# A change to a kernel

A Trainium2 kernel in raw Bass. Each change is traced through the code before it is run; then its result is given, and at the end why.

## The inputs

The reference program's inputs, by name, type and shape:

~~~text
x: float32 [8, 128, 512]
ctx_4096: float32 [8, 128, 512]
mask_BxSxS2_bk0: bool [8, 128, 128]
mask_BxSxS2_ff0: float32 [8, 128, 128]
L0_xattn_position_bias: float32 [32, 128, 128]
L0_xattn_ln_weight: float32 [512]
L0_xattn_w_q: float32 [4096, 512]
L0_xattn_w_k: float32 [4096, 512]
L0_xattn_w_v: float32 [4096, 512]
L0_xattn_w_out: float32 [512, 4096]
L0_ffn_W_org: float32 [512, 512]
L0_ffn_lora_down: float32 [8, 512, 64]
L0_ffn_lora_up: float32 [8, 64, 512]
L0_ffn_lora_keys: float32 [8, 128]
L0_ffn_Wq: float32 [128, 512]
L1_xattn_Wq: float32 [512, 512]
L1_xattn_Wk: float32 [512, 128]
L1_xattn_Wv: float32 [512, 128]
L1_xattn_Wo: float32 [512, 512]
L1_ffn_Wq: float32 [64, 512]
L1_ffn_Wr: float32 [48, 64]
L1_ffn_aux_keys: float32 [128, 64]
L1_ffn_aux_values: float32 [128, 512]
L1_ffn_Wvd: float32 [32, 512]
L1_ffn_Wvu: float32 [512, 32]
L1_ffn_Wu1: float32 [128, 512]
L1_ffn_bu1: float32 [128]
L1_ffn_Wu2: float32 [1, 128]
L1_ffn_bu2: float32 [1]
L1_ffn_gate_w1: float32 []
L1_ffn_gate_bias: float32 []
L1_ffn_log_rel: float32 [128]
L2_xattn_conv_w: float32 [1, 2, 7]
L2_xattn_bn_gamma: float32 [1]
L2_xattn_bn_beta: float32 [1]
L2_ffn_W_base: float32 [512, 512]
L2_ffn_b_base: float32 [512]
L2_ffn_W_router: float32 [8, 512]
L2_ffn_lora_A: float32 [8, 16, 512]
L2_ffn_lora_B: float32 [8, 512, 16]
L3_xattn_wq: float32 [512, 4096]
L3_xattn_wk: float32 [512, 1024]
L3_xattn_wv: float32 [512, 1024]
L3_xattn_wo: float32 [4096, 512]
L3_ffn_route_w: float32 [8, 512]
L3_ffn_A: float32 [8, 16, 512]
L3_ffn_Bw: float32 [8, 512, 16]
~~~

## The kernel

This version passes the check below. Parts that the changes do not touch are left out, as marked.

~~~python
import numpy as np
import concourse.bass as bass
from concourse import mybir
from contextlib import ExitStack
F32 = mybir.dt.float32
F32R = mybir.dt.float32r
U8 = mybir.dt.uint8
BF16 = mybir.dt.bfloat16
ALU = mybir.AluOpType
ACT = mybir.ActivationFunctionType
AX = mybir.AxisListType
P = 128
B = 8
D = 512
DC = D // P
T = B * P
BH = B // 2
HALF = BH * P
EPS = 1e-5
MASKED = -1e30
FLOOR = -1e29
def wait(eng, sem, value):
    if not (isinstance(value, int) and value <= 0):
        eng.wait_ge(sem, value)
def product(pe, out, lhs, rhs, start, stop):
    if len(lhs) == 1:
        return pe.matmul(out, lhs[0], rhs[0], start=start, stop=stop)
    pe.matmul(out, lhs[0], rhs[0], start=start, stop=False)
    pe.matmul(out, lhs[0], rhs[1], start=False, stop=False)
    return pe.matmul(out, lhs[1], rhs[0], start=False, stop=stop)
def as_f32(ap):
    return ap.bitcast(F32)
# ... lines 33 to 40 left out
        self.mv = self.sb(ctx, "mv", [P, B, 2])
        self.var_eps = self.sb(ctx, "var_eps", [P, B])
# ... lines 43 to 46 left out
        self.psum = ctx.enter_context(nc.psum_tensor("bank", [P, 8, 512], F32))
        self.bank = [self.psum[:, n, :] for n in range(8)]
# ... lines 49 to 51 left out
        self.var_done = self.sem("var_done")
        self.rstd_done = self.sem("rstd_done")
        self.xn_done = self.sem("xn_done")
        self.xt_full = self.sem("xt_full")
        self.xt_copied = self.sem("xt_copied")
        self.xt_even, self.xt_odd = self.sem("xt_even"), self.sem("xt_odd")
        self.xt_hi = self.sem("xt_hi")
# ... lines 59 to 69 left out
    def sb(self, ctx, name, shape, dt=F32):
        return ctx.enter_context(self.nc.sbuf_tensor(name, shape, dt))
    def pair(self, ctx, name, shape):
        return (self.sb(ctx, name + "_hi", shape, F32R), self.sb(ctx, name + "_lo", shape, F32R))
    def sem(self, name):
        handle = self.nc.alloc_semaphore(name=name)
        self.held.append(handle)
        return handle
# ... lines 78 to 82 left out
def norm_stage(core, xn, xt, loads, act_first=None, pool_then=None, act_then=None, dve_then=None, banks=B,
               pe_first=None, pe_then=None):
# ... lines 85 to 162 left out
class Handover:
    def __init__(self, core, sem, xn, xt, bank_of, split=True):
        self.core, self.xn, self.xt, self.bank_of = core, xn, xt, bank_of
# ... lines 166 to 170 left out
        core = self.core
# ... lines 172 to 177 left out
        core = self.core
# ... lines 179 to 182 left out
        core = self.core
# ... lines 184 to 191 left out
    def scale(self, act, b):
        core = self.core
# ... lines 194 to 196 left out
        act.activation(self.xn[:, b % self.ring, :], core.x[:, b, :], ACT.Identity, bias=self.shift[:, b:b + 1],
                       scale=core.rstd[:, b:b + 1]).then_inc(core.xn_done, 1)
    def turn(self, pe, b):
        core = self.core
# ... lines 201 to 206 left out
        core = self.core
# ... lines 208 to 213 left out
        core = self.core
# ... lines 215 to 218 left out
L0_BLOCKS = 7
CRUCIAL = 76
OTHERS = P - CRUCIAL
ROUNDS, REST = OTHERS // 8, OTHERS % 8
# ... lines 223 to 226 left out
class L0Ffn:
# ... lines 228 to 230 left out
        self.core, self.dram, self.E, self.R, self.EC = core, dram, E, R, EC
        sb = lambda name, shape, dt=F32: core.sb(ctx, "l0f_" + name, shape, dt)
        sem = lambda name: core.sem("l0f_" + name)
        pair = lambda name, shape: core.pair(ctx, "l0f_" + name, shape)
        sb("kv_place", [P, 2, DC * 2 * P])
        self.xt = pair("xt", [P, DC, T])
# ... lines 237 to 240 left out
        self.top, self.total, self.inv, self.exps = sb("top", [B, 1]), sb("total", [B, 1]), sb("inv", [B, 1]), sb("exps", [B, E])
# ... lines 242 to 257 left out
        self.ring_full, self.ring_drained = sem("ring_full"), sem("ring_drained")
# ... lines 259 to 267 left out
        _, w, first, chunks, _ = self.pieces[n]
        return w[s][:, first:first + chunks, :]
    def load(self, sp, n):
        name, w, first, chunks, width = self.pieces[n]
# ... lines 272 to 288 left out
    def scalar(self, act):
        E = self.E
        scale = 1.0 / float(np.sqrt(P))
# ... lines 292 to 300 left out
    def tensor(self, pe, turn_x, added, first_added):
        core, bank, xt, h, ring = self.core, self.core.bank, self.xt, self.h, self.RING
# ... lines 303 to 341 left out
        for b in range(B):
# ... lines 343 to 348 left out
                pe.wait_ge(self.ring_drained, 8)
            for j in range(self.EC):
# ... lines 351 to 357 stand in the diff
        for half in range(2):
            dve.wait_ge(self.query_full, half + 1)
# ... lines 360 to 365 left out
        dve.tensor_scalar(self.top[:, :], self.top[:, :], -scale, None, ALU.mult).then_inc(self.top_done, 1)
        dve.wait_ge(self.exp_done, 1)
        dve.reciprocal(self.inv[:, :], self.total[:, :]).then_inc(self.inv_done, 1)
# ... lines 369 to 375 left out
        for n in range(8):
            j, half = n // 2, n % 2
            dve.wait_ge(self.ring_full, n + 1)
# ... lines 379 to 383 left out
            for y in range(BH):
                b = half * BH + y
                last = dve.scalar_tensor_tensor(
                    h[1][:, j, b * P:(b + 1) * P], bank[ring[n % 4]][:, y * P:(y + 1) * P], coef_t[:, j, b:b + 1],
                    as_f32(h[0][:, j, b * P:(b + 1) * P]), ALU.mult, ALU.subtract)
            last.then_inc(self.ring_drained, 1)
        for b in range(B):
            dve.wait_ge(self.ring_full, 8 + b + 1)
# ... lines 392 to 397 stand in the diff
    core.powers += 1
    with ExitStack() as ctx:
        sb = lambda name, shape, dt=F32: core.sb(ctx, "l0x_" + name, shape, dt)
        pair = lambda name, shape: core.pair(ctx, "l0x_" + name, shape)
        sem = lambda name: core.sem("l0x_" + name)
# ... lines 403 to 405 left out
        xs = pair("xs", [P, L0_BLOCKS, 2, HALF])
        with ExitStack() as early:
            lnw, mask_u8 = core.sb(early, "l0x_lnw", [P, D]), core.sb(early, "l0x_mask_u8", [P, B, P], U8)
        w_q = pair("w_q", [P, L0_BLOCKS, 2, P])
        raw_q = sb("raw_q", [P, 2, DC, P])
        raw_k, raw_v = [sb("raw_k0", [P, DC, P]), sb("raw_k1", [P, DC, P])], sb("raw_v", [P, DC, 2 * P])
        v = sb("v", [P, B, 2 * P])
        w_k = [pair("w_k0", [P, DC, P]), pair("w_k1", [P, DC, P])]
        w_v = pair("w_v", [P, DC, 2 * P])
        q, k = sb("q", [P, 2, T]), sb("k", [P, T])
        comb, neg = sb("comb", [P, B, P]), sb("neg", [P, B, P], BF16)
# ... lines 417 to 419 left out
        with ExitStack() as early:
            x_sum = core.sb(early, "l0x_x_sum", [P, 4, 2, HALF])
        raw_o, w_o = sb("raw_o", [P, 2, D]), pair("w_o", [P, 2, D])
        probs_t = sb("probs_t", [P, B, P])
        bias = sb("bias", [P, 2, P])
# ... lines 425 to 427 left out
        with ExitStack() as early:
            ctx_raw = core.sb(early, "l0x_ctx_raw", [P, DC, T])
# ... lines 430 to 441 stand in the diff
        o_loaded, o_hi, o_ready = sem("o_loaded"), sem("o_hi"), sem("o_ready")
# ... lines 443 to 449 stand in the diff
        scores_full, scores_read, top_ready = sem("scores_full"), sem("scores_read"), sem("top_ready")
        exp_done, inv_done, probs_ready = sem("exp_done"), sem("inv_done"), sem("probs_ready")
# ... lines 452 to 454 left out
        N = L0_HEADS // 2
# ... lines 456 to 459 left out
        def at(p, what):
            if isinstance(p, int) and p == 0 and what == "k_odd":
                return 10
            return PER * p - 2 + ITEM[what]
# ... lines 464 to 467 left out
        def pairs(body, eng):
            body(0, True, False)
            with eng.Fori(1, N - 1) as p:
                body(p, False, False)
            body(N - 1, False, True)
# ... lines 473 to 483 stand in the diff
                    sp.dma_start(raw_k[j][:, :, :], dram["L0_k"][2 * i + j, :, :, :]).then_inc(k_loaded[j], 16)
                def load_bias(i, j):
                    wait(sp, comb_ready, 2 * i + j - 1)
                    sp.dma_start(bias[:, j, :], dram["L0_xattn_position_bias"][2 * i + j, :, :]
# ... lines 488 to 491 left out
                def load_o(i):
                    wait(sp, o_ready, i)
                    sp.dma_start(raw_o[:, :, :], dram["L0_o"][i, :, :, :]).then_inc(o_loaded, 16)
                def load_work(i):
                    wait(sp, ranked, i)
                    sp.dma_start(work[:, :, :], dram["ctx_rank"][i, :, :, :]).then_inc(work_loaded, 16)
                load_k(0, 0)
# ... lines 499 to 531 stand in the diff
                ffn.load(sp, 0)
                sp.wait_ge(k_ready[0], N)
                sp.wait_ge(k_ready[1], N)
                ffn.load(sp, 1)
                sp.wait_ge(v_ready, N)
# ... lines 537 to 539 left out
            def _(pool):
                flat = lambda t: t[:, :, :].rearrange("p a b -> p (a b)")
                def split_low(i, raw, w, hi, ready):
                    pool.wait_ge(hi, i + 1)
                    pool.tensor_tensor(flat(w[1]), flat(raw), as_f32(flat(w[0])), ALU.subtract).then_inc(ready, 1)
                def combine(i, j):
                    pool.wait_ge(bias_loaded[j], 16 * (i + 1))
                    wait(pool, scores_read, 2 * (2 * i + j))
                    pool.tensor_tensor(comb[:, :, :], neg[:, :, :], bias[:, j:j + 1, :].to_broadcast([P, B, P]),
                                       ALU.add).then_inc(comb_ready, 1)
# ... lines 550 to 556 stand in the diff
                    pool.tensor_tensor(s2, s1, a11, ALU.subtract).then_inc(q_step, 1)
                    pool.wait_ge(q_step, 4 * i - 1)
                    pool.tensor_tensor(s4, a12, s2, ALU.subtract).then_inc(q_step, 1)
                def low_queries(i):
                    pool.wait_ge(q_hi, i)
                    pool.tensor_tensor(w_q[1][:, 0:4, :, :], raw_q[:, :, :, :].rearrange("p j (c e) m -> p (j c) e m", e=2),
                                       as_f32(w_q[0][:, 0:4, :, :]), ALU.subtract)
                    pool.tensor_tensor(w_q[1][:, 4:7, :, :], w_sum[:, :, :, :], as_f32(w_q[0][:, 4:7, :, :]), ALU.subtract
                                       ).then_inc(q_ready, 1)
# ... lines 566 to 572 left out
                for half in range(2):
# ... lines 574 to 578 left out
                    for b in range(half * BH, (half + 1) * BH):
# ... lines 580 to 608 stand in the diff
                    else:
                        combine(p + 1, 0)
# ... lines 611 to 616 stand in the diff
                pairs(period, pool)
# ... lines 618 to 621 left out
            def _(pe):
                def project_k(item, back, bk, j, n):
# ... lines 624 to 628 left out
                    mm.then_inc(ring_full, 1)
                def value_bank(item, back, bk, m):
                    wait(pe, ring_drained, item - back + 1)
                    for b in (2 * m, 2 * m + 1):
                        for c in range(DC):
                            mm = product(pe, bank[bk][:, (b % 2) * 2 * P:(b % 2 + 1) * 2 * P],
                                         [cin[s][:, c, b * P:(b + 1) * P] for s in range(2)],
                                         [w_v[s][:, c, :] for s in range(2)], c == 0, c == DC - 1)
                    mm.then_inc(ring_full, 1)
# ... lines 638 to 644 stand in the diff
                    pe.wait_ge(ring_drained, item - back + 1)
                    for c in range(2):
                        mm = product(pe, bank[bk][:, :], [w_q[s][:, w, c, :] for s in range(2)],
                                     [xs[s][:, x_n, c, :] for s in range(2)], c == 0, c == 1)
                    mm.then_inc(ring_full, 1)
                def transpose_x(b):
                    pe.wait_ge(core.xn_done, b + 1)
                    wait(pe, core.xt_copied, b - BH + 1)
# ... lines 653 to 655 left out
                    mm.then_inc(core.xt_full, 1)
# ... lines 657 to 681 left out
                def project_out(i, item):
                    pe.wait_ge(o_ready, i + 1)
                    pe.wait_ge(h_drained, 4 * i + 4)
                    for b in range(B):
# ... lines 686 to 689 left out
                        mm.then_inc(ring_full, 1)
                pe.wait_ge(k_ready[0], 1)
                for c in range(DC):
                    pe.wait_ge(ctx_lo, c + 1)
                    for n in range(2):
# ... lines 695 to 697 left out
                        if c == DC - 1:
                            mm.then_inc(ring_full, 1)
# ... lines 700 to 704 left out
                    transpose_x(b)
# ... lines 706 to 712 stand in the diff
                transpose_x(7)
                pe.wait_ge(core.xt_copied, B)
                plain_query(7, 4, 3, 0, 1)
                def period(p, first, last):
# ... lines 717 to 723 left out
                    pe.wait_ge(k_ready[1], p + 1)
# ... lines 725 to 734 left out
                    transpose_probs(h, 0)
# ... lines 736 to 755 stand in the diff
                            mm = pe.matmul(bank[last_bank(b)][:, :], heads[s][:, j, b * P:(b + 1) * P], w_o[t][:, j, :],
# ... lines 757 to 759 left out
                pe.wait_ge(o_ready, N)
# ... lines 761 to 769 left out
                def last_out(b):
# ... lines 771 to 774 left out
                    out_of_head(b, 1).then_inc(ring_full, 1)
                def turn_x(b):
                    if 2 <= b < 6:
                        pe.wait_ge(ring_drained, ADDED + b)
                    if b >= 6:
                        pe.wait_ge(core.xt_copied, B + b - 5)
# ... lines 781 to 791 left out
            def _(act):
# ... lines 793 to 798 left out
                def split_high(i, raw, w, loaded, hi, free):
                    act.wait_ge(loaded, 16 * (i + 1))
                    wait(act, ring_full, free)
                    act.activation(w[0][:, :, :], raw[:, :, :], ACT.Copy).then_inc(hi, 1)
                def high_queries(i, free):
                    act.wait_ge(q_step, 4 * i)
                    wait(act, ring_full, free)
                    act.activation(w_q[0][:, 0:4, :, :], raw_q[:, :, :, :].rearrange("p j (c e) m -> p (j c) e m", e=2), ACT.Copy)
                    act.activation(w_q[0][:, 4:7, :, :], w_sum[:, :, :, :], ACT.Copy).then_inc(q_hi, 1)
# ... lines 808 to 811 left out
                def heads_high(h, j):
                    for half in range(2):
                        act.wait_ge(h_full, 2 * h + half + 1)
                        act.activation(heads[0][:, j, half * HALF:(half + 1) * HALF], bank[6 + half][:, :], ACT.Copy
                                       ).then_inc(h_hi, 1)
# ... lines 817 to 834 stand in the diff
                    act.activation(cin[0][:, c, :], ctx_raw[:, c, :], ACT.Copy).then_inc(ctx_hi, 1)
                split_high(0, raw_v, w_v, v_loaded, v_hi, 0)
# ... lines 837 to 877 stand in the diff
                norm = ffn.norm
                norm.scale(act, 0)
                norm.scale(act, 1)
# ... lines 881 to 896 left out
            def _(dve):
                def add_bias(h, j):
# ... lines 899 to 908 left out
                    dve.tensor_reduce(top[:, :], probs[j][:, :, :], AX.X, ALU.max, negate=True).then_inc(top_ready, 1)
# ... lines 910 to 916 left out
                def drain(item, bk, dst):
                    dve.wait_ge(ring_full, item + 1)
                    dve.tensor_copy(dst, bank[bk][:, :].rearrange("p (b n) -> p b n", b=dst.shape[1])
                                    if len(dst.shape) == 3 else bank[bk][:, :]).then_inc(ring_drained, 1)
# ... lines 921 to 926 left out
                q00, q01, q10, q11 = (q[:, j, n * HALF:(n + 1) * HALF] for j in range(2) for n in range(2))
# ... lines 928 to 942 left out
                def rank_start(i):
                    dve.wait_ge(work_loaded, 16 * (i + 1))
                    dve.tensor_scalar(work[:, :, :], work[:, :, :], -1.0, None, ALU.mult).then_inc(rank_step, 1)
# ... lines 946 to 948 left out
                def rank_round(i, r):
                    now = steps_before(i, r) + 1
                    rank_settle(now)
                    for n in range(TPT):
                        dve.max(top8[:, n, :], work[:, n, :]).then_inc(rank_step, 1)
                    rank_settle(now + TPT)
                    if r == ROUNDS:
                        for n in range(TPT):
                            dve.memset(top8[:, n, REST:8], TAKEN).then_inc(rank_step, 1)
                        now += TPT
                        rank_settle(now + TPT)
                    for n in range(TPT):
                        dve.match_replace(work[:, n, :], top8[:, n, :], work[:, n, :], TAKEN).then_inc(rank_step, 1)
                def rank_end(i):
                    dve.wait_ge(rank_step, steps_before(i + 1, 0))
                    dve.tensor_scalar(core.crucial[:, bass.ds(TPT * i, TPT), :], work[:, :, ::-1], TAKEN, None,
                                      ALU.not_equal).then_inc(ranked, 1)
                dve.wait_ge(k_hi[0], 1)
                dve.tensor_tensor(w_k[0][1][:, :, :], raw_k[0][:, :, :], as_f32(w_k[0][0][:, :, :]), ALU.subtract
                                  ).then_inc(k_ready[0], 1)
                for c in range(DC):
                    dve.wait_ge(ctx_hi, c + 1)
                    dve.tensor_tensor(cin[1][:, c, :], ctx_raw[:, c, :], as_f32(cin[0][:, c, :]), ALU.subtract
                                      ).then_inc(ctx_lo, 1)
                for half in range(2):
# ... lines 974 to 978 left out
                    for b in range(half * BH, (half + 1) * BH):
                        dve.bn_aggr(core.mv[:, b, :], core.stats[:, b, :]).then_inc(core.mv_done, 1)
# ... lines 981 to 983 left out
                    if half == 0:
                        for n in range(2):
                            drain(n, n, half_of(k, n))
# ... lines 987 to 1020 stand in the diff
                    if not first:
# ... lines 1022 to 1033 stand in the diff
                    add_block(at(p, "p2"), 2, q00, q00)
                    drain(at(p, "k_even0"), 0, half_of(k, 0))
                    add_block(at(p, "p3"), 3, q11, q01)
                    dve.wait_ge(ring_full, at(p, "p7") + 1)
                    dve.tensor_tensor(q10, q10, bank[1][:, :], ALU.add)
                    add_block(at(p, "p7"), 1, q11, q11)
                    drain(at(p, "k_even1"), 2, half_of(k, 1))
                    add_block(at(p, "p4"), 0, q10, q10)
                OUT_BANKS = (2, 0, 3, 1)
# ... lines 1043 to 1073 stand in the diff
                    copy_probs(LAST - 1)
                    for half in range(2):
# ... lines 1076 to 1082 left out
                def add_last(b):
                    dve.wait_ge(ring_full, OUT_LAST + b + 1)
# ... lines 1085 to 1096 left out
                add_last(5)
                add_last(6)
# ... lines 1099 to 1105 stand in the diff
    KV, G, HD = L1_GROUPS, L1_QUERIES, L1_DIM
    ROWS, COLS = 64, 32
# ... lines 1108 to 1114 left out
    with ExitStack() as ctx:
        sb = lambda name, shape, dt=F32: core.sb(ctx, "l1x_" + name, shape, dt)
        pair = lambda name, shape: core.pair(ctx, "l1x_" + name, shape)
        sem = lambda name: core.sem("l1x_" + name)
# ... lines 1119 to 1121 left out
        w_o = pair("w_o", [P, G, D])
# ... lines 1123 to 1127 left out
        probs = [sb(f"probs{n}", [P, KV, P]) for n in range(2)]
        ot, inv = sb("ot", [P, 2, G, P]), sb("inv", [P, G * KV])
        a, at = sb("a", [P, G, KV, HD]), pair("at", [P, G, P])
# ... lines 1131 to 1138 left out
        xt_hi, q_full, q_hi, q_done = sem("xt_hi"), sem("q_full"), sem("q_hi"), sem("q_done")
# ... lines 1140 to 1149 left out
        with nc.Block() as block:
# ... lines 1151 to 1165 left out
            def _(pool):
# ... lines 1167 to 1178 left out
                def split_low(n, w):
                    pool.wait_ge(w_hi, n + 1)
                    pool.tensor_tensor(w[1][:, :, :], raw[:, :, :], as_f32(w[0][:, :, :]), ALU.subtract
                                       ).then_inc(w_ready, 1)
# ... lines 1183 to 1197 left out
            def _(pe):
# ... lines 1199 to 1236 left out
                def scores(u):
                    b, g = u // G, u % G
                    tokens = slice(b * P, (b + 1) * P)
# ... lines 1240 to 1472 left out
class KeysAhead:
    def __init__(self, core, dram, first):
        self.core, self.dram = core, dram
# ... lines 1476 to 1484 left out
        core.held = []
    def hold(self, kept, ctx, suffix):
        core = self.core
# ... lines 1488 to 1535 left out
    def drain(self, act, count, first_bank=6):
        for u in range(self.copied, self.copied + count):
            item, j = self.units[u]
            out = self.core.bank[first_bank + u % 2]
            act.wait_ge(self.full, u + 1)
            if item < DC + KV_PIECES:
                half = slice((j % 2) * HALF, (j % 2 + 1) * HALF)
                act.activation(self.keys[:, 2 * (item - DC) + j // 2, half], out[:, :], ACT.Copy).then_inc(self.drained, 1)
            else:
                i = item - DC - KV_PIECES
                act.activation(self.values[:, 2 * i:2 * i + 2, j, :], out[:, 0:2 * P].rearrange("p (g d) -> p g d", g=2),
                               ACT.Copy).then_inc(self.drained, 1)
        self.copied += count
# ... lines 1549 to 1576 left out
class L1Ffn:
# ... lines 1578 to 1584 left out
        self.core, self.dram, self.ahead = core, dram, ahead
        sb = lambda name, shape, dt=F32: core.sb(ctx, "l1f_" + name, shape, dt)
# ... lines 1587 to 1590 left out
        self.xt = ahead.keys[:, KV_GROUPS // 2:KV_GROUPS, :]
# ... lines 1592 to 1597 left out
        self.top8, self.top, self.total = sb("top8", [P, B, self.TOPK]), sb("top", [P, B]), sb("total", [P, B])
# ... lines 1599 to 1604 left out
        core = self.core
        sem = lambda name: core.sem("l1f_" + name)
# ... lines 1607 to 1619 left out
        self.learned_full, self.var_done, self.lv_done = sem("learned_full"), sem("var_done"), sem("lv_done")
# ... lines 1621 to 1653 left out
        bank, SLOTS = self.core.bank, self.SLOTS
# ... lines 1655 to 1755 left out
    def keep(self, act, first, last):
        act.wait_ge(self.grown, 1)
        for b in range(first, last):
            act.activation(self.core.x[:, b, :], self.core.x[:, b, :], ACT.Identity, bias=self.core.shift[:, b:b + 1],
                           scale=self.grow[:, b:b + 1]).then_inc(self.y_done, 1)
# ... lines 1761 to 1840 left out
        core, x, u, gate, lv, lsum, consts = self.core, self.core.x, self.u, self.gate, self.lv, self.lsum, self.consts
# ... lines 1842 to 1886 left out
def l2_attention(core, dram, ahead):
    nc, x, bank = core.nc, core.x, core.bank
# ... lines 1889 to 1892 left out
    with ExitStack() as ctx:
        sb = lambda name, shape, dt=F32: core.sb(ctx, "l2x_" + name, shape, dt)
        sem = lambda name: core.sem("l2x_" + name)
        xn, xt = sb("xn", [P, B, D]), sb("xt", [P, DC, T])
# ... lines 1897 to 1912 left out
        norm_stage(core, xn, xt, loads, banks=6, pe_first=lambda pe: ahead.multiply(pe, 2), act_first=keys_before,
                   pool_then=lambda pool: ahead.low(pool, 6), pe_then=lambda pe: ahead.multiply(pe, 1))
# ... lines 1915 to 1924 left out
        with nc.Block() as block:
# ... lines 1926 to 1986 left out
            def _(act):
# ... lines 1988 to 2006 left out
                for c in range(DC):
                    for b in range(B):
                        last = act.activation(fc[:, c, b * P:(b + 1) * P], fc[:, c, b * P:(b + 1) * P], ACT.Copy,
                                              scale=amap[:, c, 0, b:b + 1])
# ... lines 2011 to 2091 left out
def routed_ffn(core, dram, name, top_k, softmax, base, scaling, out=None, ahead=None):
    nc, x, bank = core.nc, core.x, core.bank
    E, R = 8, 16
    with ExitStack() as ctx:
        sb = lambda n, shape, dt=F32: core.sb(ctx, name + "_" + n, shape, dt)
        sem = lambda n: core.sem(name + "_" + n)
        xn, xt = sb("xn", [P, B, D]), sb("xt", [P, DC, T])
        w_a, w_b = sb("w_a", [P, DC, P + E]), sb("w_b", [P, D])
        p, wide, wide2 = sb("p", [P, B, E]), sb("wide", [P, B, E, E]), sb("wide2", [P, B, E, E])
        before = sb("before", [P, 1, E, E])
# ... lines 2102 to 2104 left out
        if base:
            w_base, bias = sb("w_base", [P, DC, D]), sb("bias", [P, D])
# ... lines 2107 to 2269 left out
        self.core, self.dram, self.out = core, dram, out
        sb = lambda n, shape, dt=F32: core.sb(ctx, "l3f_" + n, shape, dt)
        sem = lambda n: core.sem("l3f_" + n)
        self.xt, xn = sb("xt", [P, DC, T]), sb("xn", [P, BH, D])
        self.w_a, self.w_b = sb("w_a", [P, DC, P + E]), sb("w_b", [P, D])
        self.before, self.p = sb("before", [P, 1, E, E]), sb("p", [P, B, E])
# ... lines 2276 to 2284 left out
        bank = self.core.bank[self.A_BANKS[first]]
        width, at = P + self.E, first % BH % 3
# ... lines 2287 to 2296 left out
        E, before = self.E, self.before
# ... lines 2298 to 2323 left out
        core, x, E, R = self.core, self.core.x, self.E, self.R
# ... lines 2325 to 2360 left out
def l3_layer(core, dram, ahead, out):
    nc, x, bank = core.nc, core.x, core.bank
    GROUPS, G = 8, 4
# ... lines 2364 to 2366 left out
        sb = lambda name, shape, dt=F32: core.sb(ctx, "l3x_" + name, shape, dt)
        pair = lambda name, shape: core.pair(ctx, "l3x_" + name, shape)
        sem = lambda name: core.sem("l3x_" + name)
        heads = [pair("heads01", [P, 2, T]), pair("heads23", [P, 2, T])]
        probs = [sb("probs0", [P, B, P]), sb("probs1", [P, B, P])]
        w_q1, w_o = pair("w_q1", [P, 2, DC, P]), pair("w_o", [P, 2, D])
# ... lines 2373 to 2377 left out
        raw_q, raw_o = raw, raw[:, :, :, :].rearrange("p j c m -> p j (c m)")
# ... lines 2379 to 2400 left out
        mask_loaded = sem("mask_loaded")
        ring_full, ring_drained = sem("ring_full"), sem("ring_drained")
# ... lines 2403 to 2408 left out
        N = GROUPS
# ... lines 2410 to 2421 left out
        def raw_at(g, what, last=False):
# ... lines 2423 to 2435 left out
                def load_q(n, turn):
                    sp.wait_ge(raw_ready, turn)
                    sp.dma_start(raw_q[:, :, :, :], dram["L3_q"][n, :, :, :, :]).then_inc(raw_loaded, 16)
# ... lines 2439 to 2458 left out
                def split_low(item, w):
                    f = flat4 if len(w[0].shape) == 4 else flat
                    pool.wait_ge(raw_hi, item + 1)
                    pool.tensor_tensor(f(w[1]), flat4(raw), as_f32(f(w[0])), ALU.subtract).then_inc(raw_ready, 1)
# ... lines 2463 to 2632 left out
                def split_high(item, src, w, free):
                    act.wait_ge(raw_loaded, 16 * (item + 1))
                    wait(act, ring_full, free)
                    sl = tuple(slice(None) for _ in w[0].shape)
                    act.activation(w[0][sl], src, ACT.Copy).then_inc(raw_hi, 1)
# ... lines 2638 to 2783 left out
        core = Core(nc, ctx)
# ... lines 2785 to 2860 left out
    dram = {name: nc.dram_tensor(name + "_dram", a.shape, mybir.dt.from_np(a.dtype), kind="ExternalInput").ap()
            for name, a in arrays.items()}
# ... lines 2863 to 2866 left out
~~~

## The check

Each version is built for the chip and then run in the instruction-level simulator with its race detector on. The run must end, and the outputs must be finite and agree with the reference within bounds. A version can fail by a data race, a semaphore race, a deadlock, NaN or inf, wrong values, a read of memory that it has not written, or a refusal by the build. The simulator fills memory that was never written with NaN and refuses most reads of bytes that still belong to an earlier tile.

## Change 1, to the kernel above

~~~diff
--- before.py
+++ after.py
@@ -351,7 +351,7 @@
                 mm = product(pe, bank[ring[b % 4]][:, :], [h[s][:, j, part] for s in range(2)],
                              [w_up[s][:, j, :] for s in range(2)], False, j == self.EC - 1)
             mm.then_inc(self.ring_full, 1)
-    def vector(self, dve):
+    def vector(self, dve, between):
         core, x, bank, h, ring = self.core, self.core.x, self.core.bank, self.h, self.RING
         E, R, EC, coef_t = self.E, self.R, self.EC, self.coef_t
         scale = 1.0 / float(np.sqrt(P))
@@ -392,6 +392,7 @@
             dve.tensor_tensor(x[:, b, :], x[:, b, :], bank[ring[b % 4]][:, :], ALU.add).then_inc(self.ring_drained, 1)
             dve.wait_ge(self.ring_drained, 8 + b + 1)
             core.statistics(dve, b)
+            between(b)
 def l0_layer(core, dram):
     nc, x, bank = core.nc, core.x, core.bank
     core.norms += 1
@@ -430,12 +431,16 @@
         with ExitStack() as early:
             xt = core.sb(early, "l0x_xt", [P, DC, T])
         heads = pair("heads", [P, 2, T])
-        probs = [sb("probs0", [P, B, P + 1]), sb("probs1", [P, B, P + 1])]
+        probs = [sb("probs0", [P, B, P + 1])]
+        with ExitStack() as early:
+            raw_q0 = core.sb(early, "l0x_raw_q0", [P, 2, DC, P])
+        probs.append(sb("probs1", [P, B, P + 1]))
         idle = sb("idle", [P, 1])
         work, top8 = sb("work", [P, TPT, P]), sb("top8", [P, TPT, 8])
         x_loaded = [sem(f"x_loaded{b}") for b in range(B)]
         ctx_loaded = [sem(f"ctx_loaded{c}") for c in range(DC)]
         lnw_loaded, mask_loaded = sem("lnw_loaded"), sem("mask_loaded")
+        q0_loaded = sem("q0_loaded")
         q_loaded, q_step, q_hi, q_ready = sem("q_loaded"), sem("q_step"), sem("q_hi"), sem("q_ready")
         k_loaded, k_hi, k_ready = ([sem(f"{s}{j}") for j in range(2)] for s in ("k_loaded", "k_hi", "k_ready"))
         v_loaded, v_hi, v_ready = sem("v_loaded"), sem("v_hi"), sem("v_ready")
@@ -443,7 +448,9 @@
         bias_loaded = [sem("bias_loaded0"), sem("bias_loaded1")]
         ctx_hi, ctx_lo = sem("ctx_hi"), sem("ctx_lo")
         var2_done, r2_done, shift_done = sem("var2_done"), sem("r2_done"), sem("shift_done")
+        xt_hi = sem("xt_hi")
         scaled, lift_done, h_added = sem("scaled"), sem("lift_done"), sem("h_added")
+        xt_done = sem("xt_done")
         xs_sum, xs_hi, xs_ready = sem("xs_sum"), sem("xs_hi"), sem("xs_ready")
         cst, neg_ready, comb_ready = sem("cst"), sem("neg_ready"), sem("comb_ready")
         ring_full, ring_drained = sem("ring_full"), sem("ring_drained")
@@ -473,11 +480,13 @@
         def x_block(n):
             c, half = ((0, 0), (1, 0), (1, 1), (0, 1))[n]
             return xt[:, 2 * c:2 * c + 2, half * HALF:(half + 1) * HALF]
-        SUMS = {3: 3, 4: 0, 5: 1, 6: 2}
+        T1, T2, T3, T4 = 4, 5, 3, 6
+        SUMS = {T1: 3, T2: 0, T3: 1, T4: 2}
         with nc.Block() as block:
             @block.sync
             def _(sp):
                 def load_q(i):
+                    wait(sp, q_ready, i - 1)
                     sp.dma_start(raw_q[:, :, :, :], dram["L0_q"][i, :, :, :, :]).then_inc(q_loaded, 16)
                 def load_k(i, j):
                     wait(sp, k_ready[j], i)
@@ -499,33 +508,32 @@
                 for c in range(DC):
                     sp.dma_start(ctx_raw[:, c, :], dram["ctx_t"][:, c, :]).then_inc(ctx_loaded[c], 16)
                 load_v(0)
+                sp.dma_start(mask_u8[:, :, :], dram["mask_b_q"]).then_inc(mask_loaded, 16)
                 for b in range(B):
                     sp.dma_start(x[:, b, :], dram["x"][b, :, :]).then_inc(x_loaded[b], 16)
                     if b == 3:
                         sp.dma_start(lnw[:, :], dram["L0_xattn_ln_weight"]).then_inc(lnw_loaded, 16)
-                sp.dma_start(mask_u8[:, :, :], dram["mask_b_q"]).then_inc(mask_loaded, 16)
-                load_q(0)
+                sp.dma_start(raw_q0[:, :, :, :], dram["L0_q"][0, :, :, :, :]).then_inc(q0_loaded, 16)
                 load_bias(0, 0)
                 load_k(0, 1)
+                load_q(1)
                 load_work(0)
                 def period(p, first, last):
                     if not last:
                         load_k(p + 1, 0)
                     load_bias(p, 1)
                     if not last:
-                        if first:
-                            sp.wait_ge(ring_full, 10)
-                        else:
-                            sp.wait_ge(q_ready, p)
-                        load_q(p + 1)
+                        if not first:
+                            load_q(p + 1)
                         load_v(p + 1)
                         load_k(p + 1, 1)
                     if first:
-                        sp.wait_ge(xs_ready, L0_BLOCKS)
+                        sp.wait_ge(xs_ready, 4)
                     load_o(p)
                     if not last:
                         load_bias(p + 1, 0)
-                        load_work(p + 1)
+                    if not first:
+                        load_work(p)
                 pairs(period, sp)
                 sp.wait_ge(q_ready, N - 1)
                 sp.wait_ge(ring_full, at(N - 2, "p4") + 1)
@@ -550,7 +558,7 @@
                 def sum_queries(i):
                     s1, s2, s4 = (w_sum[:, n, :, :] for n in range(3))
                     a11, a12, a21, a22 = (raw_q[:, j, 2 * c:2 * c + 2, :] for j in range(2) for c in range(2))
-                    pool.wait_ge(q_loaded, 16 * (i + 1))
+                    pool.wait_ge(q_loaded, 16 * i)
                     pool.tensor_tensor(s1, a21, a22, ALU.add).then_inc(q_step, 1)
                     pool.wait_ge(q_step, 4 * i - 3)
                     pool.tensor_tensor(a21, a11, a21, ALU.subtract).then_inc(q_step, 1)
@@ -580,29 +588,25 @@
                         pool.wait_ge(scaled, b + 1)
                         pool.tensor_tensor(xr[:, b, :], xr[:, b, :], lnw[:, :], ALU.mult).then_inc(core.xn_done, 1)
                 split_low(0, raw_k[1], w_k[1], k_hi[1], k_ready[1])
-                pool.wait_ge(mask_loaded, 16)
-                pool.tensor_scalar(neg[:, :, :], mask_u8[:, :, :], 1.0, -MASKED, ALU.subtract, ALU.mult
-                                   ).then_inc(neg_ready, 1)
                 pool.wait_ge(neg_ready, 1)
                 combine(0, 0)
-                for n in range(3):
-                    pool.wait_ge(xs_hi, n + 1)
-                    pool.tensor_tensor(xs[1][:, n, :, :], x_block(n), as_f32(xs[0][:, n, :, :]), ALU.subtract
-                                       ).then_inc(xs_ready, 1)
+                sum_queries(1)
+                low_queries(1)
                 def grow_x(b):
                     pool.tensor_scalar(x[:, b, :], x[:, b, :], grow[:, b:b + 1], lift[:, b:b + 1], ALU.mult, ALU.add
                                        ).then_inc(h_added, 1)
                 def period(p, first, last):
                     combine(p, 1)
-                    if not last:
-                        sum_queries(p + 1)
-                        split_low(p + 1, raw_k[0], w_k[0], k_hi[0], k_ready[0])
-                        low_queries(p + 1)
                     if first:
                         pool.wait_ge(core.var_done, 1)
                         pool.tensor_tensor(core.rstd[:, :], core.var_eps[:, :], core.neg_half[:, :], ALU.pow
                                            ).then_inc(core.rstd_done, 1)
-                        pool.wait_ge(lift_done, 2)
+                    if not last and not first:
+                        sum_queries(p + 1)
+                    if not last:
+                        split_low(p + 1, raw_k[0], w_k[0], k_hi[0], k_ready[0])
+                    if not last and not first:
+                        low_queries(p + 1)
                     if last:
                         for n in range(3):
                             ffn.low(pool, n)
@@ -611,6 +615,7 @@
                         split_low(p + 1, raw_k[1], w_k[1], k_hi[1], k_ready[1])
                         split_low(p + 1, raw_v, w_v, v_hi, v_ready)
                     if first:
+                        pool.wait_ge(lift_done, 2)
                         for b in range(B):
                             grow_x(b)
                     split_low(p, raw_o, w_o, o_hi, o_ready)
@@ -638,7 +643,7 @@
                 def plain_query(item, back, bk, j, n):
                     wait(pe, ring_drained, item - back + 1)
                     for c in range(DC):
-                        mm = product(pe, bank[bk][:, :], [raw_q[:, j, c, :]], [xt[:, c, n * HALF:(n + 1) * HALF]],
+                        mm = product(pe, bank[bk][:, :], [raw_q0[:, j, c, :]], [xt[:, c, n * HALF:(n + 1) * HALF]],
                                      c == 0, c == DC - 1)
                     mm.then_inc(ring_full, 1)
                 def block_product(item, back, bk, w, x_n):
@@ -706,7 +711,7 @@
                 value_bank(5, 4, 1, 3)
                 transpose_x(4)
                 transpose_x(5)
-                pe.wait_ge(q_loaded, 16)
+                pe.wait_ge(q0_loaded, 16)
                 pe.wait_ge(core.xt_copied, BH)
                 plain_query(6, 4, 2, 0, 0)
                 transpose_x(6)
@@ -736,20 +741,22 @@
                     if last:
                         weigh_values(h, 0)
                         return
-                    if first:
-                        pe.wait_ge(xs_ready, L0_BLOCKS)
                     pe.wait_ge(q_ready, p + 1)
                     block_product(at(p, "p1"), 3, 0, 0, 0)
-                    block_product(at(p, "p6"), 3, 3, 5, 5)
+                    if first:
+                        pe.wait_ge(xs_ready, 2)
+                    block_product(at(p, "p6"), 3, 3, 5, T2)
                     weigh_values(h, 0)
-                    block_product(at(p, "p5"), 3, 1, 4, 4)
+                    block_product(at(p, "p5"), 3, 1, 4, T1)
                     block_product(at(p, "p2"), 4, 2, 1, 1)
                     pe.wait_ge(k_ready[0], p + 2)
                     project_k(at(p, "k_even0"), 4, 0, 0, 0)
                     block_product(at(p, "p3"), 4, 3, 6, 2)
-                    block_product(at(p, "p7"), 4, 1, 2, 3)
+                    if first:
+                        pe.wait_ge(xs_ready, 4)
+                    block_product(at(p, "p7"), 4, 1, 2, T3)
                     project_k(at(p, "k_even1"), 4, 2, 0, 1)
-                    block_product(at(p, "p4"), 4, 0, 3, 6)
+                    block_product(at(p, "p4"), 4, 0, 3, T4)
                 def out_of_head(b, j):
                     for s in range(2):
                         for t in range(2 - s):
@@ -817,18 +824,18 @@
                 def scale_x(b):
                     act.activation(xr[:, b, :], x[:, b, :], ACT.Identity, bias=shift[:, b:b + 1], scale=r2[:, b:b + 1]
                                    ).then_inc(scaled, 1)
-                def copy_x(b):
+                def high_x(b):
                     act.wait_ge(core.xt_full, b + 1)
-                    act.activation(xt[:, :, b * P:(b + 1) * P],
-                                   bank[4 + b % BH][:, :].rearrange("p (c t) -> p c t", c=DC), ACT.Copy
-                                   ).then_inc(core.xt_copied, 1)
-                def high_x(n):
-                    if n < 3:
-                        act.wait_ge(core.xt_copied, BH if n < 2 else B)
+                    tokens = slice(b % BH * P, (b % BH + 1) * P)
+                    if b < BH:
+                        act.activation(xs[0][:, 0:2, :, tokens], bank[4 + b][:, :].rearrange("p (k e t) -> p k e t", k=2, e=2),
+                                       ACT.Copy).then_inc(xt_hi, 1)
                     else:
-                        act.wait_ge(xs_sum, n - 2)
-                    src = x_block(n) if n < 3 else x_sum[:, SUMS[n], :, :]
-                    act.activation(xs[0][:, n, :, :], src, ACT.Copy).then_inc(xs_hi, 1)
+                        act.activation(xs[0][:, 2, :, tokens], bank[b][:, 2 * P:4 * P].rearrange("p (e t) -> p e t", e=2),
+                                       ACT.Copy).then_inc(xt_hi, 1)
+                def high_sum(n, order):
+                    act.wait_ge(xs_sum, order)
+                    act.activation(xs[0][:, n, :, :], x_sum[:, SUMS[n], :, :], ACT.Copy).then_inc(xs_hi, 1)
                 split_high(0, raw_k[0], w_k[0], k_loaded[0], k_hi[0], 0)
                 for c in range(DC):
                     act.wait_ge(ctx_loaded[c], 16)
@@ -837,41 +844,44 @@
                 act.wait_ge(shift_done, 1)
                 for b in range(BH):
                     scale_x(b)
-                act.wait_ge(ctx_lo, DC)
+                act.wait_ge(mask_loaded, 16)
+                act.activation(neg[:, :, :], mask_u8[:, :, :], ACT.Copy, bias=MASKED, scale=-MASKED).then_inc(neg_ready, 1)
                 act.wait_ge(shift_done, 2)
                 for b in range(BH):
                     scale_x(BH + b)
-                    copy_x(b)
+                    high_x(b)
                 split_high(0, raw_k[1], w_k[1], k_loaded[1], k_hi[1], 0)
-                high_x(0)
-                high_x(1)
                 for b in range(BH, B):
-                    copy_x(b)
-                for n in range(2, L0_BLOCKS):
-                    high_x(n)
+                    high_x(b)
+                high_queries(1, 0)
+                high_sum(T1, 1)
+                high_sum(T2, 2)
                 def period(p, first, last):
                     h = 2 * p
                     if not first:
                         copy_probs(h - 1)
                     exps(h, 0)
-                    if not first:
+                    if first:
+                        high_sum(T3, 3)
+                        high_sum(T4, 4)
+                    else:
                         heads_high(h - 1, 1)
                     if last:
                         act.wait_ge(ring_full, at(N - 2, "p4") + 1)
                         for n in range(3):
                             ffn.high(act, n)
+                        split_high(p, raw_o, w_o, o_loaded, o_hi, at(p, "out") + B)
                     else:
                         split_high(p + 1, raw_k[0], w_k[0], k_loaded[0], k_hi[0], 2 if first else at(p - 1, "k_even1") + 1)
-                        high_queries(p + 1, 0 if first else at(p - 1, "p4") + 1)
+                        if not first:
+                            high_queries(p + 1, at(p - 1, "p4") + 1)
                     copy_probs(h)
-                    if first:
-                        pass
                     exps(h + 1, 1)
                     if not last:
                         heads_high(h, 0)
                         split_high(p + 1, raw_k[1], w_k[1], k_loaded[1], k_hi[1], at(p, "k_odd") + 2)
                         split_high(p + 1, raw_v, w_v, v_loaded, v_hi, 6 if first else at(p, "v") + 4)
-                    split_high(p, raw_o, w_o, o_loaded, o_hi, 0 if first else at(p, "out") + B)
+                        split_high(p, raw_o, w_o, o_loaded, o_hi, 0 if first else at(p, "out") + B)
                 pairs(period, act)
                 copy_probs(LAST)
                 heads_high(LAST, 1)
@@ -987,34 +997,52 @@
                     dve.wait_ge(r2_done, half + 1)
                     dve.scalar_tensor_tensor(shift[:, part], core.mv[:, part, 0], -1.0, r2[:, part], ALU.mult, ALU.mult
                                              ).then_inc(shift_done, 1)
+                dve.tensor_scalar_add(core.var_eps[:, :], core.mv[:, :, 1], EPS).then_inc(core.var_done, 1)
                 for m in range(3):
                     drain(2 + m, (2 + m) % 4, v[:, 2 * m:2 * m + 2, :])
+                def copy_x(b):
+                    dve.wait_ge(core.xt_full, b + 1)
+                    dve.tensor_copy(xt[:, :, b * P:(b + 1) * P], bank[4 + b % BH][:, :].rearrange("p (c t) -> p c t", c=DC)
+                                    ).then_inc(xt_done, 1)
+                    tokens = slice(b % BH * P, (b % BH + 1) * P)
+                    dve.wait_ge(xt_hi, b + 1)
+                    if b < BH:
+                        dve.tensor_tensor(xs[1][:, 0:2, :, tokens], bank[4 + b][:, :].rearrange("p (k e t) -> p k e t", k=2, e=2),
+                                          as_f32(xs[0][:, 0:2, :, tokens]), ALU.subtract).then_inc(core.xt_copied, 1)
+                    else:
+                        dve.tensor_tensor(xs[1][:, 2, :, tokens], bank[b][:, 2 * P:4 * P].rearrange("p (e t) -> p e t", e=2),
+                                          as_f32(xs[0][:, 2, :, tokens]), ALU.subtract).then_inc(core.xt_copied, 1)
+                for b in range(BH):
+                    copy_x(b)
                 drain(5, 1, v[:, 6:8, :])
+                copy_x(4)
+                copy_x(5)
                 drain(6, 2, q00)
+                copy_x(6)
+                copy_x(7)
                 b11, b21, b22, b12 = (x_block(n) for n in range(4))
                 total = lambda n: x_sum[:, SUMS[n], :, :]
-                dve.wait_ge(core.xt_copied, B)
-                dve.tensor_tensor(total(3), b22, b12, ALU.subtract).then_inc(xs_sum, 1)
-                dve.tensor_tensor(total(4), b12, b11, ALU.subtract).then_inc(xs_sum, 1)
-                drain(7, 3, q01)
-                dve.wait_ge(xs_sum, 2)
-                dve.tensor_tensor(total(5), b22, total(4), ALU.subtract).then_inc(xs_sum, 1)
-                dve.wait_ge(xs_sum, 3)
-                dve.tensor_tensor(total(6), b21, total(5), ALU.subtract).then_inc(xs_sum, 1)
-                def low_x(n):
-                    dve.wait_ge(xs_hi, n + 1)
+                def low_sum(n, order):
+                    dve.wait_ge(xs_hi, order)
                     dve.tensor_tensor(xs[1][:, n, :, :], total(n), as_f32(xs[0][:, n, :, :]), ALU.subtract
                                       ).then_inc(xs_ready, 1)
+                dve.wait_ge(xt_done, B)
+                dve.wait_ge(core.xt_copied, B)
+                dve.tensor_tensor(total(T1), b12, b11, ALU.subtract).then_inc(xs_sum, 1)
+                dve.wait_ge(xs_sum, 1)
+                dve.tensor_tensor(total(T2), b22, total(T1), ALU.subtract).then_inc(xs_sum, 1)
+                drain(7, 3, q01)
                 def step_even(p, first):
                     h = 2 * p
                     add_bias(h, 0)
                     if first:
-                        low_x(3)
+                        low_sum(T1, 1)
+                        low_sum(T2, 2)
                         drain(8, 0, q10)
-                        low_x(4)
-                        low_x(5)
+                        dve.tensor_tensor(total(T3), b22, b12, ALU.subtract).then_inc(xs_sum, 1)
+                        dve.wait_ge(xs_sum, 2)
+                        dve.tensor_tensor(total(T4), b21, total(T2), ALU.subtract).then_inc(xs_sum, 1)
                         drain(9, 2, q11)
-                        low_x(6)
                     else:
                         copy_probs(h - 1)
                     drain(at(p, "k_odd"), 3, half_of(k, 0))
@@ -1022,12 +1050,15 @@
                         heads_low(h - 1, 1)
                     drain(at(p, "k_odd") + 1, 1, half_of(k, 1))
                     normalise(h, 0)
-                def step_odd(p):
+                def step_odd(p, first):
                     h = 2 * p + 1
                     add_bias(h, 1)
                     copy_probs(h - 1)
                     drain(at(p, "p1"), 0, q00)
                     add_block(at(p, "p6"), 3, q00, q10)
+                    if first:
+                        low_sum(T3, 3)
+                        low_sum(T4, 4)
                     heads_low(h - 1, 0)
                     add_block(at(p, "p5"), 1, q10, q11)
                     normalise(h, 1)
@@ -1043,31 +1074,26 @@
                 def period(p, first, last):
                     step_even(p, first)
                     if first:
-                        dve.tensor_scalar_add(core.var_eps[:, :], core.mv[:, :, 1], EPS).then_inc(core.var_done, 1)
                         dve.wait_ge(core.rstd_done, 1)
                         dve.tensor_scalar_add(grow[:, :], core.rstd[:, :], 1.0).then_inc(lift_done, 1)
                         dve.scalar_tensor_tensor(lift[:, :], core.mv[:, :, 0], -1.0, core.rstd[:, :], ALU.mult, ALU.mult
                                                  ).then_inc(lift_done, 1)
                     else:
-                        rank_start(p)
+                        rank_start(p - 1)
                         for m in range(4):
                             drain(at(p, "v") + m, OUT_BANKS[m], v[:, 2 * m:2 * m + 2, :])
                             if m < 3:
-                                rank_round(p, m)
+                                rank_round(p - 1, m)
                         for m in range(4):
                             add_out(at(p, "out"), 2 * m, OUT_BANKS[2 * m % 4])
                             add_out(at(p, "out"), 2 * m + 1, OUT_BANKS[(2 * m + 1) % 4])
-                            rank_round(p, 3 + m)
-                        rank_end(p)
+                            rank_round(p - 1, 3 + m)
+                        rank_end(p - 1)
                     if last:
                         last_step()
                         return
-                    step_odd(p)
+                    step_odd(p, first)
                     if first:
-                        rank_start(p)
-                        for r in range(ROUNDS + 1):
-                            rank_round(p, r)
-                        rank_end(p)
                         dve.wait_ge(h_added, B)
                 def last_step():
                     add_bias(LAST, 1)
@@ -1099,7 +1125,15 @@
                 add_last(7)
                 for b in range(BH, B):
                     norm.low(dve, b)
-                ffn.vector(dve)
+                def rank_on(b):
+                    if b == 0:
+                        rank_start(N - 1)
+                        rank_round(N - 1, 0)
+                    if b < ROUNDS:
+                        rank_round(N - 1, b + 1)
+                    elif b == ROUNDS:
+                        rank_end(N - 1)
+                ffn.vector(dve, rank_on)
 L1_GROUPS, L1_QUERIES, L1_DIM = 8, 4, 16
 def l1_layer(core, dram, ahead, ffn):
     nc, x, bank, psum = core.nc, core.x, core.bank, core.psum
~~~

### Trace

1. Hunks in order.
- `L0Ffn.vector` gains the callback `between(b)`.
- New `raw_q0` [P,2,4,128] fp32, 4096 B, freed early, so `probs1` (4128 B) takes its bytes. New semaphores `q0_loaded`, `xt_hi`, `xt_done`.
- `T1..T4 = 4,5,3,6`; `SUMS = {4:3, 5:0, 3:1, 6:2}`.
- SP: `load_q` waits on `q_ready`; mask loads earlier; `load_q(1)` in the prologue; `load_o(0)` waits `xs_ready` 4; `load_work(p)` one period later.
- Pool: `q_loaded` wait becomes `16 * i`; the `neg` op and the `xs[1]` lows go; `sum_queries(1)`, `low_queries(1)` move up; `lift_done` wait moves down.
- PE: `plain_query` reads `raw_q0`; the `xs_ready` wait splits into 2 and 4.
- ACT: `copy_x` goes; `high_x(b)` reads banks 4..7 into `xs[0]`; `high_sum`; ACT builds `neg`; the `ctx_lo` wait goes; the last `w_o` split moves.
- DVE: new `copy_x(b)` reads banks 4..7 into `xt` and `xs[1]`; sums reordered; `var_eps` earlier; ranking shifted to `p - 1`; `rank_on`.

2. Operands. ACT reads uint8 `mask_u8` from SBUF and writes bf16 `neg`: `mask * 1e30 - 1e30` gives 0 for 1 and -1e30 for 0, equal to the old `(mask - 1) * 1e30`. The new `dve.tensor_tensor` has one PSUM input and one SBUF input, within the one-PSUM-input rule. Pool touches no PSUM. Space grows by nothing, since `raw_q0` lies under `probs1`.

3. Block indices. `x_block(0)` is chunks 0-1, half 0; `x_block(1)` chunks 2-3, half 0; `x_block(2)` chunks 2-3, half 1. For b=0..3, `"p (k e t) -> p k e t"` puts chunk 2k+e in `xs[:, k, e, tokens]`, which is blocks 0 and 1. For b=4..7, `bank[b]` equals `bank[4 + b % BH]` and columns 256:512 are chunks 2-3, block 2. Old slot 4 was `b12 - b11`, 5 was `b22 - total(4)`, 3 was `b22 - b12`, 6 was `b21 - total(5)`; T1, T2, T3, T4 carry those same numbers. The values agree.

4. Who reads banks 4..7 after a transpose? PE ends `transpose_x(b)` with `mm.then_inc(core.xt_full, 1)`. Before the change only ACT read the bank. Now:
- ACT `high_x(b)`: `act.wait_ge(core.xt_full, b + 1)`, then `act.activation(xs[0][...], bank[4 + b]...)`, incrementing `xt_hi`.
- DVE `copy_x(b)`: `dve.wait_ge(core.xt_full, b + 1)`, then `dve.tensor_copy(xt[...], bank[4 + b % BH]...)`, incrementing `xt_done`; only after that comes `dve.wait_ge(xt_hi, b + 1)`.

b=0: both engines are released by `xt_full` = 1 and read bank 4 on all 128 partitions. Is DVE's copy behind ACT's read? Its nearest earlier waits are `ring_full` 3, 4, 5; PE's printed waits there are on `ring_drained`, `xn_done`, `ctx_lo`, `k_ready`, none on `xt_hi`, and `xt_copied` is not awaited for b<4. Is ACT's read behind the copy? ACT waits on `mask_loaded`, `shift_done` 2 and `xt_full`; `xt_done` is awaited only by DVE itself. b=1: DVE has seen `xt_hi` 1, which covers bank 4 only, and reads bank 5 with `high_x(1)` unordered. b=7: DVE has seen `xt_hi` 7, `high_x(7)` makes it 8, so bank 7 is shared likewise. The Trainium skill, page "PSUM — Partial Sum Buffer", states that two engines on one bank and quadrant at once collide, a ScalarE read against a VectorE read included, whatever the columns. The second DVE read is closed by `dve.wait_ge(xt_hi, b + 1)`; the `tensor_copy` stands above that wait. Eight unordered ACT/DVE pairs result, the first on bank 4.

5. Reuse of those banks. `wait(pe, core.xt_copied, b - BH + 1)` for b=4 needs 1, given by DVE's subtract after `xt_hi` 1, so ACT's read is complete. The `tensor_copy` precedes it in DVE's queue and carries a different semaphore; PE's later reads of `xt` lean on the same `xt_copied`. That page calls the queue strict FIFO, and this point ranks far below step 4.

6. The removed `act.wait_ge(ctx_lo, DC)`. It guarded `xt`, which is allocated after the freed `ctx_raw`. The writer is now DVE, behind `xt_full`; PE waited `ctx_lo` up to `c + 1` = 4 before its transposes, and each `ctx_lo` follows `ctx_hi`. Both readers of `ctx_raw` are done.

7. Queries. `load_q(1)` waits `q_ready` 0, skipped, and `q_loaded` reaches 16 = `16 * 1`. `load_q(2)` in period 1 waits `q_ready` 1; `sum_queries(2)` waits 32. The counts hold to i = N-1. `w_q[0]` lies over `lnw` and `mask_u8`: `high_queries(1, 0)` waits `q_step` 4, which Pool raises after `neg_ready` 1, and follows `xt_full` 8, which follows `xn_done` 8. The writers of `probs1` over `raw_q0` are in lines left out.

8. Sums. `xs_sum` 1, 2 come in the prologue, 3, 4 in `step_even(0)`. `high_sum` waits 1..4 in that order; `low_sum` waits `xs_hi` 1..4. PE needs T2 and T1 after `xs_ready` 2, T3 and T4 after 4; blocks 0-2 are covered by `pe.wait_ge(core.xt_copied, B)`. `raw_o` over `x_sum` is loaded after `xs_ready` 4. `heads[0]` over `xt` is written after `high_sum(T4, 4)` has seen the last `xt` read. No cycle: `low_sum(T3, 3)` follows `p6`, which needs only `xs_ready` 2.

9. Prologue liveness. `copy_x(0)` needs `xt_hi` 1, which needs `shift_done` 2, issued earlier on DVE. `drain(6)` follows `copy_x(5)`, and PE issues item 6 after transposes 4 and 5 with `xt_copied` 4. Pool's `low_queries(1)` waits for ACT after `high_x(7)`, which needs nothing later from Pool. `rstd` follows `combine(0, 1)`, needing only `scores_read` 2 and the bias load. It advances.

10. Ranking. OTHERS = 52, ROUNDS = 6. Period 1 ranks 0 from the prologue load; `load_work(1)` waits `ranked` 1, raised in DVE period 1. `rank_on`: b=0 start, rounds 0 and 1; b=1..5 rounds 2..6; b=6 end. Seven rounds, as in a period. In the last period SP now waits `ranked` N-1 before the ffn loads; that needs the out items, which need `heads_high(h - 1, 1)`, issued before `ffn.high`. PE's order there is partly left out; the printed lines form no cycle.

11. Weighing. Indices, counts and liveness close on printed lines. The unordered ScalarE and VectorE reads of bank 4 at b=0, repeated through b=7, lack an ordering edge on every schedule and come in the prologue, ahead of the `probs1` overlay and the last-period waits. The forecast is a PSUM bank conflict reported as a data race; a pass would need the detector to accept two unordered readers of one bank.

Verdict before the run: it fails with a data race (chance of passing: 27 in 100).

### Result

The version failed with a data race.

~~~text
PsumBankConflict: PSUM bank conflict (core 0): Activation READ(bank) and the earlier DVE READ(bank) both use PSUM bank 4, partitions 0-31, and nothing orders them: the earlier instruction is DVE instruction #32 and engine Activation is only synchronized with DVE instructions through #27.
Prior Instruction I-2170 : DVE TensorCopy wait:S[xt_full]>=1 out=[dt.float32@l0x_xt_set:[[4096, 128], [1024, 4], [1, 128]]] in=[dt.float32@bank_set+2048:[[4096, 128], [1, 512]]]  update:S[l0x_xt_done]++1
Current Instruction I-1852 : ACT Activation wait:S[xt_full]>=1 out=[dt.float32r@l0x_xs_hi_set:[[7168, 128], [512, 4], [1, 128]]] in=[dt.float32@bank_set+2048:[[4096, 128], [1, 512]], 0, 1, 0] func=ActivationFunctionType.Copy  update:S[l0x_xt_hi]++1
~~~

## Trying a fix

Step 4 found this fault: DVE's `tensor_copy` and ACT's `high_x` both read bank 4 on `xt_full` 1, the message's I-2170 and I-1852. The repair has to order each pair for b=0..7, so `xt_hi` must be awaited before DVE's first read, not its second.

~~~diff
--- before.py
+++ after.py
@@ -1002,9 +1002,8 @@
                     drain(2 + m, (2 + m) % 4, v[:, 2 * m:2 * m + 2, :])
                 def copy_x(b):
-                    dve.wait_ge(core.xt_full, b + 1)
+                    dve.wait_ge(xt_hi, b + 1)
                     dve.tensor_copy(xt[:, :, b * P:(b + 1) * P], bank[4 + b % BH][:, :].rearrange("p (c t) -> p c t", c=DC)
                                     ).then_inc(xt_done, 1)
                     tokens = slice(b % BH * P, (b % BH + 1) * P)
-                    dve.wait_ge(xt_hi, b + 1)
                     if b < BH:
                         dve.tensor_tensor(xs[1][:, 0:2, :, tokens], bank[4 + b][:, :].rearrange("p (k e t) -> p k e t", k=2, e=2),
~~~

`xt_hi` at b + 1 means that ACT has finished reading bank 4 + b % 4, and ACT itself waited for `xt_full`, so the transpose is covered too. Both DVE reads now follow ACT's. PE reuses the bank only after `xt_copied`, raised by the later DVE read. No new cycle arises: `high_x(b)` waits on nothing that `copy_x(b)` raises. The left-out writers of `probs1` over `raw_q0` and the last period's ranking could still hide a second fault. Chance of passing: 77 in 100.

The patched version passed the check.

The run confirms that `xt_hi`, awaited before DVE's `tensor_copy`, orders each pair of reads; the patched version was not run on a chip. The patch cures the fault and keeps the change. It gives up the overlap of that copy with ACT's read of the same bank, which was the conflict itself. Awaiting `xt_hi` first is not the only order that would serve: `high_x(b)` could wait for `xt_done` at b + 1 in place of `xt_full`, so that ACT reads after the copy; no run tried it. The pass does not single out the `probs1` overlay or the ranking shift, which no run tested alone.

## Why change 1 failed

The rule that decides the case is in the Trainium skill, page "PSUM — Partial Sum Buffer": two engines must not access one bank and quadrant at once, even if both only read. In the original kernel only ACT's `copy_x` read these banks after `transpose_x`. A chip would be harmed when the reads overlap: that page reports status 1004 and mostly wrong data for colliding readers.

The trace in hindsight. Step 4 decided the case and holds. The message settles step 11's doubt: the detector refuses two unordered readers of one bank.

Step 5's lesser point, PE leaning on `xt_copied` for the `tensor_copy`, remains in the patched version, and the check accepts it. The pass also shows no fault, in the simulator, from the `probs1` overlay and the last-period waits.

Steps 2, 6, 7 and 8 assumed where the allocator places tensors after a free. Step 8's "last `xt` read" is true of DVE's reads alone: `drain(9, 2, q11)` stands after the last sum, so `xs_sum` 4 does not show that PE's item 9, in left-out lines, is done. Part of step 10's PE order is left out too.

To carry over. When a change makes two engines access one PSUM bank and quadrant, reads included, check that each such pair is ordered: the later access must stand behind the completion of the earlier one, for example by a direct wait or by a chain of waits through other engines. A shared wait on PE's "full" semaphore does not order the two readers.
